# A change to a kernel

A Trainium2 kernel in Tile. Each change is traced through the code before it is run; then its result is given, and at the end why.

## The inputs

From the reference program:

~~~python
kernel_name = 'mk_xattn_ffn_d1_seqx_r4_3b9cda'
~~~

The reference program's inputs, by name, type and shape:

~~~text
x: float32 [8, 256, 512]
ctx_2048: float32 [8, 256, 512]
mask_Bx1x2048_fk1: float32 [8, 1, 512]
L0_xattn_Wq: float32 [256, 256]
L0_xattn_bq: float32 [256]
L0_xattn_Wk: float32 [256, 256]
L0_xattn_bk: float32 [256]
L0_xattn_Wv: float32 [256, 256]
L0_xattn_bv: float32 [256]
L0_ffn_router_w: float32 [8, 512]
L0_ffn_shared_gate: float32 [352, 512]
L0_ffn_shared_up: float32 [352, 512]
L0_ffn_shared_down: float32 [512, 352]
L0_ffn_w_gate: float32 [8, 352, 512]
L0_ffn_w_up: float32 [8, 352, 512]
L0_ffn_w_down: float32 [8, 512, 352]
~~~

## The kernel

This version passes the check below.

~~~python
from collections import deque
from contextlib import ExitStack
import concourse.bass as bass
import concourse.tile as tile
from concourse import mybir
from concourse.masks import make_identity, make_upper_triangular
from concourse._compat import with_exitstack
F32 = mybir.dt.float32
BF16 = mybir.dt.bfloat16
I32 = mybir.dt.int32
AF = mybir.ActivationFunctionType
ALU = mybir.AluOpType
AX = mybir.AxisListType
PSUM = bass.MemoryType.PSUM
P = 128
B, C, T = 8, 256, 512
HEADS, HD = 16, 16
E, I = 8, 352
NKC = T // P
ICH = [(0, 128), (128, 128), (256, 96)]
ECH = [(0, 128), (128, 128), (I - 128, 128)]
BIG = 1.0e6
EPS = 1e-5
NG = 4
NSTEP = 4
NB = B - 1
NS = 2 * B - 1
ROWS = NS * P
NOWHERE = 1 << 20
NT = 2 * NS + E - 1
@with_exitstack
def xattn_ffn_kernel(
    ctx: ExitStack,
    tc: tile.TileContext,
    x: bass.AP,
    src: bass.AP,
    mask: bass.AP,
    Wq: bass.AP,
    bq: bass.AP,
    Wk: bass.AP,
    bk: bass.AP,
    Wv: bass.AP,
    bv: bass.AP,
    router_w: bass.AP,
    shared_gate: bass.AP,
    shared_up: bass.AP,
    shared_down: bass.AP,
    w_gate: bass.AP,
    w_up: bass.AP,
    w_down: bass.AP,
    out: bass.AP,
):
    nc = tc.nc
    ctx.enter_context(tc.manual_schedule())
    def pool(name, bufs, **kw):
        return ctx.enter_context(tc.tile_pool(name=name, bufs=bufs, **kw))
    const = pool("const", 1)
    wts = pool("wts", 1)
    one = pool("one", 1)
    two = pool("two", 2)
    three = pool("three", 3)
    four = pool("four", 4)
    five = pool("five", 5)
    six = pool("six", 6)
    dram = pool("dram", 1, space=bass.MemoryType.DRAM)
    ps_s = pool("ps_s", 1, space=PSUM)
    ps_av = pool("ps_av", 1, space=PSUM)
    ps_m = pool("ps_m", 2, space=PSUM)
    ring = deque([1, 2, 0])
    def bank(shape, dt, name, own=False):
        ring.rotate(-1)
        i = 0 if own else ring[-1]
        if i == 0:
            return ps_m.tile(shape, dt, tag="long", name=name, bufs=1)
        if i in (3, 4):
            return ps_s.tile(shape, dt, tag=f"s{i - 2}", name=name)
        if i == 5:
            return ps_av.tile(shape, dt, tag="av", name=name)
        return ps_m.tile(shape, dt, tag="mm", name=name)
    turn = [0]
    def evacuate(dst, ps):
        turn[0] ^= 1
        if turn[0]:
            nc.vector.tensor_copy(dst, ps)
        else:
            nc.scalar.copy(dst, ps)
    S = {}
    def load_batch(b, queues=None):
        q1, q2 = queues or (nc.sync, nc.sync)
        xt = two.tile([P, 2, T], F32, tag="x", name=f"x{b}")
        q1.dma_start(out=xt, in_=x[b].rearrange("(h p) t -> p h t", p=P))
        mb = one.tile([P, T], F32, tag="mb", name=f"mb{b}")
        q2.dma_start(out=mb, in_=mask[b, 0].partition_broadcast(P))
        ct = one.tile([P, 2, T], F32, tag="ctx", name=f"ctx{b}")
        q1.dma_start(out=ct, in_=src[b].rearrange("(h p) t -> p h t", p=P))
        S[b] = {"x": xt, "mb": mb, "ctx": ct}
    def load_square(W, queue=nc.scalar):
        nat = five.tile([P, 2, C], F32, tag="acc", name="wnat")
        queue.dma_start(out=nat, in_=W.rearrange("(o p) c -> p o c", p=P))
        return nat
    S[0] = {
        "x": two.tile([P, 2, T], F32, tag="x", name="x0"),
        "mb": one.tile([P, T], F32, tag="mb", name="mb0"),
        "ctx": one.tile([P, 2, T], F32, tag="ctx", name="ctx0"),
    }
    mrow = three.tile([1, T], F32, tag="e", name="mrow")
    bflat = three.tile([2 * NG, 4, HD], F32, tag="e", name="bflat")
    rnat = three.tile([E, T], F32, tag="e", name="rnat")
    nc.sync.dma_start(out=mrow, in_=mask[0])
    wq_nat = load_square(Wq)
    for i in range(2):
        nc.sync.dma_start(out=S[0]["x"][:, i, :], in_=x[0, i * P : i * P + P, :])
    for side, bias in enumerate((bq, bk)):
        nc.scalar.dma_start(
            out=bflat[NG * side : NG * side + NG], in_=bias.rearrange("(c j d) -> c j d", j=4, d=HD)
        )
    wk_nat = load_square(Wk)
    for i in range(2):
        nc.sync.dma_start(out=S[0]["ctx"][:, i, :], in_=src[0, i * P : i * P + P, :])
    wv_nat = load_square(Wv, nc.sync)
    nc.sync.dma_start(out=rnat, in_=router_w)
    ident = const.tile([P, P], F32, name="ident")
    make_identity(nc, ident)
    rowis = const.tile([P, 32], F32, name="rowis")
    nc.vector.tensor_reduce(rowis, ident.rearrange("p (j r) -> p r j", j=4), AX.X, ALU.add)
    alpha = const.tile([P, 2, 2, NG // 2], F32, name="alpha")
    beta = const.tile([P, 2, 2], F32, name="beta")
    mine = const.tile([P, 2], F32, name="mine")
    mhalf = const.tile([P, 1], F32, name="mhalf")
    nc.gpsimd.memset(mhalf, -0.5)
    ones = const.tile([1, P], F32, name="ones")
    nc.gpsimd.memset(ones, 1.0)
    rank = const.tile([P, E], F32, name="rank")
    identb = const.tile([P, P], BF16, name="identb")
    before = const.tile([P, P], BF16, name="before")
    onesb = const.tile([P, P], BF16, name="onesb")
    base0 = const.tile([P, E], F32, name="base0")
    upto = const.tile([P, E, E], F32, name="upto")
    eights = const.tile([P, 8], F32, name="eights")
    thirds = const.tile([P, 3], F32, name="thirds")
    ncol = const.tile([P, 1], F32, name="ncol")
    tv = const.tile([P, NT], F32, name="tv")
    place0 = const.tile([P, 2, 2], F32, name="place0")
    HZ = []
    for i in range(2):
        HZ.append(const.tile([P, I], BF16, name=f"hz{i}"))
    bvb = const.tile([P, C], F32, name="bvb")
    NM = []
    for i in range(2):
        nm = const.tile([P, NSTEP, P], F32, name=f"nm{i}")
        NM.append(nm)
    xs = dram.tile([P * P, T], BF16, name="xs")
    whose = dram.tile([E * ROWS + P, 2], F32, name="whose")
    gu16 = dram.tile([E, 2, I, T], BF16, name="gu16")
    d16 = dram.tile([E, T, I], BF16, name="d16")
    zs = dram.tile([2 * ROWS, T], BF16, name="zs")
    ACC = [[dram.tile([P, T], F32, name=f"accd{b}_{tt}") for tt in range(2)] for b in range(NB - 1)]
    scattered = {}
    def scatter(to, rows, what, **bounds):
        i = nc.gpsimd.indirect_dma_start(
            to[:, :], bass.IndirectOffsetOnAxis(ap=rows, axis=0), what, None, **bounds
        ).ins
        before = scattered.setdefault(to.name, [])
        for j in before:
            tc.declare_no_dep(i, j, reason="no row is written twice")
        before.append(i)
    terms = const.tile([P, 2, 2, NG // 2], F32, name="terms")
    odd = const.tile([P, 2], F32, name="odd")
    def row_terms():
        nc.vector.tensor_reduce(odd, rowis.rearrange("p (r a) -> p a r", a=2), AX.X, ALU.add)
        nc.vector.memset(terms, 0.0)
        for a in range(2):
            r = HD * (1 - a)
            R0, R1, R2 = (rowis[:, r + i : r + i + 1] for i in range(3))
            nc.vector.tensor_reduce(mine[:, a : a + 1], rowis[:, HD * a : HD * a + HD], AX.X, ALU.add)
            nc.vector.tensor_scalar(beta[:, 0, a : a + 1], R0, -BIG, None, ALU.mult)
            nc.vector.tensor_add(beta[:, 1, a : a + 1], R0, R1)
            for R, big in ((R1, -BIG), (R0, BIG)):
                nc.vector.scalar_tensor_tensor(
                    terms[:, 0, a], R.to_broadcast([P, 2]), big, terms[:, 0, a], ALU.mult, ALU.add
                )
            nc.vector.tensor_sub(terms[:, 1, a], terms[:, 1, a], R1.to_broadcast([P, 2]))
            nc.vector.tensor_add(beta[:, 1, a : a + 1], beta[:, 1, a : a + 1], R2)
    bnat = const.tile([2 * NG, 4, 2, HD], F32, name="bnat")
    def bias_terms():
        for a in range(2):
            nc.scalar.mul(bnat[:, :, a, :], bflat, odd[: 2 * NG, a : a + 1])
        pt = ps_m.tile([P, 2, NG // 2, 2], F32, tag="long", name="pt", bufs=1)
        nc.tensor.transpose(
            pt.rearrange("p s c a -> p (s c a)"), bnat.rearrange("r j a d -> r (j a d)"), ident[: 2 * NG, : 2 * NG]
        )
        def spread_out():
            of = lambda side: pt[:, side].rearrange("p c a -> p a c")
            nc.vector.scalar_tensor_tensor(alpha[:, 0], of(0), 0.25, terms[:, 0], ALU.mult, ALU.add)
            nc.vector.tensor_add(alpha[:, 1], of(1), terms[:, 1])
        return spread_out
    WqT = wts.tile([P, 2, 2, 4, 2, HD], F32, name="WqT")
    WkT = wts.tile([P, 2, 2, 4, 2, HD], F32, name="WkT")
    WvT = wts.tile([P, 2, C], F32, name="WvT")
    def turn_square(nat, pool, tag):
        pt = pool.tile([P, 2, 2, P], F32, tag=tag, name="pt")
        for kc in range(2):
            for oh in range(2):
                nc.tensor.transpose(pt[:, kc, oh, :], nat[:, oh, kc * P : (kc + 1) * P], ident)
        return pt.rearrange("p k o c -> p k (o c)")
    guT = wts.tile([P, E, 2, NKC, I], BF16, name="guT")
    dT = wts.tile([P, E, 3, T], BF16, name="dT")
    sguT = wts.tile([P, 2, NKC, I + E], F32, name="sguT")
    sdT = wts.tile([P, 3, T], F32, name="sdT")
    def turn_router():
        nat = rnat
        pt = ps_m.tile([P, NKC, E], F32, tag="mm", name="pt")
        for kc in range(NKC):
            nc.tensor.transpose(pt[:, kc, :], nat[:, kc * P : (kc + 1) * P], ident[:E, :E])
        nc.scalar.copy(sguT[:, 1, :, I:], pt)
    def weight_thunks():
        def up_rows(W, dst, ic):
            i0, n = ICH[ic]
            nat = five.tile([P, T], F32, tag="acc", name="wnat")
            nc.sync.dma_start(out=nat[:n, :], in_=W[i0 : i0 + n, :])
            def go():
                pt = ps_m.tile([P, NKC, P], F32, tag="mm", name="pt")
                for kc in range(NKC):
                    nc.tensor.transpose(pt[:, kc, :n], nat[:n, kc * P : (kc + 1) * P], ident[:n, :n])
                nc.scalar.copy(dst[:, :, i0 : i0 + n], pt[:, :, :n])
            return go
        def down_rows(W, dst, hc):
            nat = five.tile([P, I], F32, tag="acc", name="wnat")
            nc.sync.dma_start(out=nat, in_=W[hc * P : (hc + 1) * P, :])
            def go():
                pt = ps_m.tile([P, 3, P], F32, tag="mm", name="pt")
                for ic, (i0, n) in enumerate(ICH):
                    nc.tensor.transpose(pt[:n, ic, :], nat[:, i0 : i0 + n], ident)
                cols = slice(hc * P, (hc + 1) * P)
                nc.scalar.copy(dst[:, 0:2, cols], pt[:, 0:2, :])
                nc.scalar.copy(dst[: ICH[2][1], 2, cols], pt[: ICH[2][1], 2, :])
            return go
        def of(gate, up, down, gu, d):
            for m, W in ((0, gate), (1, up)):
                for ic in range(3):
                    yield lambda W=W, m=m, ic=ic: up_rows(W, gu[:, m], ic)
            for hc in range(NKC):
                yield lambda hc=hc: down_rows(down, d, hc)
        todo = list(of(shared_gate, shared_up, shared_down, sguT, sdT))
        ahead = deque()
        def one_more():
            while todo and len(ahead) < 4:
                ahead.append(todo.pop(0)())
            ahead.popleft()()
        return [(0.5, one_more)] * len(todo)
    def expert_weights():
        flat = lambda t: t.rearrange("a c -> (a c)").rearrange("(n m) -> n m", n=16)
        def cast(e, i):
            W, to = ((w_gate, gu16[e, 0]), (w_up, gu16[e, 1]), (w_down, d16[e]))[i]
            nc.gpsimd.dma_start(out=flat(to), in_=flat(W[e]))
        def turned(e, i):
            if i < 2:
                nc.sync.dma_start_transpose(out=guT[:, e, i], in_=gu16[e, i])
            else:
                nc.sync.dma_start_transpose(out=dT[:, e, 0:2], in_=d16[e, :, : 2 * P])
                nc.sync.dma_start_transpose(out=dT[:, e, 2], in_=d16[e, :, I - P :])
                nc.gpsimd.memset(dT[: 3 * P - I, e, 2], 0.0)
        return [[lambda e=e, i=i, f=f: f(e, i) for e in range(E) for i in range(3)] for f in (cast, turned)]
    def norm_stats(row):
        mv = four.tile([P, 2], F32, tag="mv", name="mv")
        st = two.tile([P, 6], F32, tag="st", name="st")
        nc.vector.bn_stats(st, row)
        nc.vector.bn_aggr(mv, st)
        ve = two.tile([P, 1], F32, tag="ve", name="ve")
        nc.vector.tensor_scalar(ve, mv[:, 1:2], EPS, None, ALU.add)
        rs = four.tile([P, 1], F32, tag="rs", name="rs")
        nc.gpsimd.tensor_tensor(rs, ve, mhalf, ALU.pow)
        return mv, rs
    def mask_context(b, engine=nc.gpsimd):
        s = S[b]
        for i in range(2):
            engine.tensor_mul(s["ctx"][:, i, :], s["ctx"][:, i, :], s["mb"])
    def start_stats(b, i):
        s = S[b]
        s["stats", i] = norm_stats(s["x"][:, i, :])
    def start_norm(b, engine):
        s = S[b]
        s["xm"] = xm = one.tile([P, 2, T], F32, tag="xm", name=f"xm{b}")
        for i in range(2):
            mv, rs = s["stats", i]
            engine.tensor_scalar(xm[:, i, :], s["x"][:, i, :], mv[:, 0:1], rs, ALU.subtract, ALU.mult)
        for i in range(2):
            engine.tensor_mul(xm[:, i, :], xm[:, i, :], s["mb"])
    def project_v(b, only):
        if only == 0:
            V = two.tile([P, 4, HEADS // 2, 3, HD], F32, tag="V", name=f"V{b}")
            nc.gpsimd.memset(V[:, :, :, 1, :].rearrange("p s h d -> p (s h) d"), 1.0)
            S[b]["V"] = V
        V = S[b]["V"]
        ct = S[b]["ctx"]
        by_pair = lambda t: t.rearrange("p (h o d) -> p o h d", o=2, d=HD)
        for sc in (only,):
            ps = ps_m.tile([P, C], F32, tag="mm", name="psv")
            for kc in range(2):
                nc.tensor.matmul(
                    ps, ct[:, kc, sc * P : (sc + 1) * P], WvT[:, kc, :], start=(kc == 0), stop=(kc == 1)
                )
            for odd in range(2):
                nc.vector.scalar_tensor_tensor(
                    V[:, sc, :, 2 * odd, :],
                    by_pair(bvb)[:, odd], mcol[:, b * 4 + sc : b * 4 + sc + 1], by_pair(ps)[:, odd],
                    ALU.mult, ALU.add,
                )
    QK = {}
    EXTRA = {}
    def extra_rows(G, side, engine, which=(0, 1)):
        b, g = divmod(G, NG)
        if True:
            for a in which:
                t = three.tile([P, T], F32, tag="extra", name=f"extra{side}_{G + a}")
                at, be = alpha[:, side, a, g // 2 : g // 2 + 1], beta[:, side, a : a + 1]
                if engine is nc.scalar:
                    nc.scalar.activation(t, S[b]["mb"], AF.Identity, bias=be, scale=at)
                else:
                    engine.tensor_scalar(t, S[b]["mb"], at, be, ALU.mult, ALU.add)
                EXTRA[G + a, side] = t
    def project_qk(G, side, by_parts=False):
        b, g = divmod(G, NG)
        W, rhs = ((WqT, S[b]["xm"]), (WkT, S[b]["ctx"]))[side]
        ps = ps_m.tile([P, T], F32, tag="mm", name="psk" if side else "psq")
        def product(kc):
            nc.tensor.matmul(
                ps, W[:, kc, g // 2].rearrange("p j a d -> p (j a d)"), rhs[:, kc, :],
                start=(kc == 0), stop=(kc == 1),
            )
        def rows(a):
            t = four.tile([P, T], F32, tag="qk"[side], name=f"{'qk'[side]}{G + a}")
            nc.vector.scalar_tensor_tensor(
                t, ps, mine[:, a : a + 1], EXTRA.pop((G + a, side)), ALU.mult, ALU.add
            )
            QK.setdefault(G + a, []).append(t)
        if by_parts:
            return product, rows
        for i in range(2):
            product(i)
        for a in range(2):
            rows(a)
    def row_max(G, tci, half, tag="s1", later=False):
        q, k = QK[G]
        ps = ps_s.tile([P, 2, T], F32, tag=tag, name=tag)
        for jj in range(2):
            r = slice(32 * (2 * half + jj), 32 * (2 * half + jj) + 32)
            nc.tensor.matmul(ps[:, jj, :], q[r, tci * P : (tci + 1) * P], k[r, :], start=True, stop=True)
        c0 = 64 * half + HD * (1 - G % 2) + 2
        best = lambda: nc.vector.reduce_max(NM[G % 2][:, tci, c0 : c0 + 33 : 32], ps, axis=AX.X)
        if later:
            return best
        best()
    def take_max(G):
        q, _ = QK[G]
        ps = ps_m.tile([P, T], F32, tag="mm", name="psn")
        for tci in range(NSTEP):
            nc.tensor.transpose(ps[:, tci * P : (tci + 1) * P], NM[G % 2][:, tci, :], ident)
        nc.vector.tensor_sub(q, q, ps)
    ET = {}
    def exp_scores(G, sc, half, tag="s2"):
        q, k = QK[G]
        if (G, sc) not in ET:
            ET[G, sc] = {}
        ps = ps_s.tile([P, 2, T], F32, tag=tag, name="s2")
        for jj in range(2):
            r = slice(32 * (2 * half + jj), 32 * (2 * half + jj) + 32)
            nc.tensor.matmul(ps[:, jj, :], k[r, sc * P : (sc + 1) * P], q[r, :], start=True, stop=True)
        e = three.tile([P, 2, T], F32, tag="e", name="e")
        nc.scalar.activation(e, ps, AF.Exp)
        ET[G, sc][half] = e
    AVT = {}
    def attend(G, sc):
        b, g = divmod(G, NG)
        V = S[b]["V"]
        if sc == 0:
            AVT[G] = ps_av.tile([P, T], F32, tag="av", name="av")
        et = ET.pop((G, sc))
        for j in (2, 3, 0, 1):
            nc.tensor.matmul(
                AVT[G][32 * j : 32 * j + 32, :],
                V[:, sc, 2 * g + j // 2, j % 2 : j % 2 + 2, :].rearrange("p o d -> p (o d)"),
                et[j // 2][:, j % 2, :],
                start=(sc == 0),
                stop=(sc == NSTEP - 1),
            )
    UT = {}
    def divide_copy(G):
        u = one.tile([P, T], F32, tag="u", name=f"u{G}")
        nc.scalar.copy(u, AVT.pop(G))
        UT[G] = u
    OT = {}
    def divide(G):
        b, g = divmod(G, NG)
        u = UT.pop(G)
        ps = ps_m.tile([P, NSTEP, P], F32, tag="mm", name="psd")
        for tci in range(NSTEP):
            nc.tensor.transpose(ps[:, tci, :], u[:, tci * P : (tci + 1) * P], ident)
        if g % 2 == 0:
            OT[b, g // 2] = one.tile([P, NSTEP, 2, 4, HD], F32, tag="O", name=f"O{G}")
        blocks = ps.rearrange("p c (h k d) -> p (c h) k d", k=4, d=HD)
        rd = two.tile([P, 2 * NSTEP, 2, 1], F32, tag="rd16", name="rd")
        nc.vector.reciprocal(rd[:, :, :, 0], blocks[:, :, 1:3, 0])
        m = mcol[:, 4 * b : 4 * b + 4].rearrange("p (c o) -> p c o", o=1)
        by_c = rd.rearrange("p (c h) o x -> p c (h o x)", h=2)
        nc.vector.tensor_mul(by_c, by_c, m.to_broadcast([P, NSTEP, 4]))
        for o in range(2):
            nc.vector.tensor_mul(
                OT[b, g // 2][:, :, g % 2, o::2, :],
                ps.rearrange("p c (h k d) -> p c h k d", k=4, d=HD)[:, :, :, 3 * o, :],
                rd.rearrange("p (c h) o x -> p c h o x", h=2)[:, :, :, o, :].to_broadcast([P, NSTEP, 2, HD]),
            )
    def residual(b, tt):
        s = S[b]
        ps = ps_m.tile([P, T], F32, tag="mm", name="psx")
        O = OT.pop((b, tt)).rearrange("p c g j d -> p c (g j d)")
        for tci in range(NSTEP):
            nc.tensor.transpose(ps[:, tci * P : (tci + 1) * P], O[:, tci, :], ident)
        acc = five.tile([P, T], F32, tag="acc", name=f"acc{b}_{tt}")
        nc.vector.tensor_add(acc, s["x"][:, tt, :], ps)
        s["acc", tt] = acc
    def token_stats(b, tt):
        S[b]["tstats", tt] = norm_stats(S[b]["acc", tt])
    def token_norm(b, tt, engine=nc.gpsimd):
        s = S[b]
        acc = s["acc", tt]
        mv, rs = s.pop(("tstats", tt))
        xn = one.tile([P, T], F32, tag="rd", name="xn")
        engine.tensor_scalar(xn, acc, mv[:, 0:1], rs, ALU.subtract, ALU.mult)
        engine.tensor_add(acc, acc, xn)
        s["xn", tt] = xn
    LATE = {}
    def late(tag, n=4):
        if tag not in LATE:
            LATE[tag] = one.tile([P, n, T], BF16, tag=tag, name="late_" + tag)
        return LATE[tag]
    def turn_tokens(b, tt):
        s = S[b]
        xn = s.pop(("xn", tt))
        if tt == 0:
            s["xT"] = two.tile([P, NKC, C], F32, tag="xT", name=f"xT{b}")
        ps = ps_m.tile([P, NKC, P], F32, tag="mm", name="pst")
        for kc in range(NKC):
            nc.tensor.transpose(ps[:, kc, :], xn[:, kc * P : (kc + 1) * P], ident)
        cols = slice(tt * P, (tt + 1) * P)
        nc.scalar.copy(s["xT"][:, :, cols], ps)
        if (b, tt) == (B - 1, 1):
            s["xTb"] = late("xm")[:, 0, :].rearrange("p (k n) -> p k n", n=P)
            nc.vector.tensor_copy(s["xTb"], ps)
        else:
            s["xnb", tt] = two.tile([P, T], BF16, tag="xnb", name="xnb")
            (nc.vector if b == B - 1 else nc.gpsimd).tensor_copy(s["xnb", tt], xn)
    def route(b, tts=(0, 1)):
        n = len(tts)
        sm = lambda nm, k=E: one.tile([P, n, k], F32, tag=f"r{n}_" + nm, name=nm)
        wide = lambda t: t.to_broadcast([P, n, E])
        rank2 = rank.rearrange("p (o e) -> p o e", o=1).to_broadcast([P, n, E])
        both = one.tile([P, 2, n, E], F32, tag=f"r{n}_hit", name="hit")
        t = {}
        def logits():
            ps = ps_m.tile([P, n, E], F32, tag="mm", name="psr")
            for i, tt in enumerate(tts):
                cols = slice(tt * P, (tt + 1) * P)
                if "logT" in S[b]:
                    nc.tensor.transpose(ps[:, i, :], S[b]["logT"][:, cols], ident[:E, :E])
                else:
                    for kc in range(NKC):
                        nc.tensor.matmul(
                            ps[:, i, :], S[b]["xT"][:, kc, cols], sguT[:, 1, kc, I:],
                            start=(kc == 0), stop=(kc == NKC - 1),
                        )
            t["w"] = sm("w")
            nc.vector.tensor_copy(t["w"], ps)
        def shift():
            w, m = t["w"], sm("m", 1)
            nc.vector.reduce_max(m[:, :, 0], w, axis=AX.X)
            nc.vector.tensor_sub(w, w, wide(m))
            nc.scalar.activation(w, w, AF.Exp)
        def weights():
            w, m = t["w"], sm("m", 1)
            nc.vector.reduce_sum(m[:, :, 0], w, axis=AX.X)
            nc.vector.reciprocal(m, m)
            nc.vector.tensor_mul(w, w, wide(m))
        def pick(i):
            left = t["w"] if i == 0 else t["left"]
            best = sm("best", 1)
            t[i] = hit = both[:, i]
            nc.vector.reduce_max(best[:, :, 0], left, axis=AX.X)
            nc.vector.tensor_tensor(hit, left, wide(best), ALU.is_equal)
            nc.vector.tensor_mul(hit, hit, rank2)
        def first(i):
            first, hit = sm("first", 1), t[i]
            nc.vector.reduce_max(first[:, :, 0], hit, axis=AX.X)
            nc.vector.tensor_tensor(hit, hit, wide(first), ALU.is_equal)
            if i == 0:
                t["left"] = sm("left")
                nc.vector.scalar_tensor_tensor(t["left"], hit, -2.0, t["w"], ALU.mult, ALU.add)
        def combine():
            nc.vector.tensor_add(t[0], t[0], t[1])
            comb16 = one.tile([P, n, E], BF16, tag=f"r{n}_comb16", name="comb16")
            nc.vector.tensor_mul(comb16, t["w"], t[0])
            S[b]["comb"] = comb = sm("comb")
            nc.vector.tensor_scalar(comb, comb16, 0.5, None, ALU.mult)
        def of_choice(x):
            return x.rearrange("p (o t) e -> p o t e", o=1).to_broadcast([P, 2, n, E])
        def share():
            w16 = one.tile([P, n, E], BF16, tag=f"r{n}_comb16", name="comb16")
            nc.vector.tensor_copy(w16, t["w"])
            part = one.tile([P, 2, n, E], F32, tag=f"r{n}_part", name="part")
            nc.vector.scalar_tensor_tensor(part, both, 0.5, of_choice(w16), ALU.mult, ALU.mult)
            t["who"] = who = two.tile([P, 2, n, 2], F32, tag=f"r{n}_who", name="who")
            nc.vector.reduce_sum(who[:, :, :, 1], part, axis=AX.X)
            nc.vector.tensor_scalar(
                who[:, :, :, 0], place0[:, :, tts[0] : tts[0] + n], float(b * C), None, ALU.add
            )
            t["h16"] = h16 = one.tile([P, n, E], BF16, tag=f"r{n}_h16", name="h16")
            nc.vector.tensor_add(h16, t[0], t[1])
        def count():
            h16 = t["h16"]
            ps = ps_m.tile([P, n + 1, E], F32, tag="mm", name="psc")
            for i in range(n + 1):
                for j in range(min(i + 1, n)):
                    nc.tensor.matmul(
                        ps[:, i], before if i == j else onesb, h16[:, j], start=(j == 0), stop=(j == min(i, n - 1))
                    )
            start = NEXT[0]
            t["row"] = row = sm("row")
            nc.vector.tensor_tensor(
                row, ps[:, :n], start.rearrange("p (o e) -> p o e", o=1).to_broadcast([P, n, E]), ALU.add
            )
            NEXT[0] = two.tile([P, E], F32, tag="r_next", name="next")
            nc.vector.tensor_add(NEXT[0], start, ps[:, n])
        def place():
            part = one.tile([P, 2, n, E], F32, tag=f"r{n}_part", name="part")
            nc.vector.tensor_mul(part, both, of_choice(t["row"]))
            pos = one.tile([P, 2, n], F32, tag=f"r{n}_pos", name="pos")
            nc.vector.reduce_sum(pos, part, axis=AX.X)
            at = two.tile([P, 2, n], I32, tag=f"r{n}_at", name="at")
            nc.vector.tensor_copy(at, pos)
            for i, tt in enumerate(tts):
                for c in range(2):
                    scatter(xs, at[:, c, i : i + 1], S[b]["xnb", tt][:, :])
                    scatter(whose, at[:, c, i : i + 1], t["who"][:, c, i])
        ends = [combine] if (b, tts) == (B - 1, (1,)) else [share, count, place]
        return [
            (0.0, go) for go in (
                logits, shift, weights, lambda: pick(0), lambda: first(0), lambda: pick(1), lambda: first(1), *ends
            )
        ]
    PACKED = (NT + 7) // 8
    THIRDS = (NT + 2) // 3
    NEXT = [base0]
    M = {}
    def expert_map():
        sm = lambda nm, n: one.tile([P] + n, F32, tag="m_" + nm, name=nm)
        t = {}
        row8 = lambda x: x.rearrange("p (o e) -> p o e", o=1)
        col = lambda x: x.rearrange("p (n o) -> p n o", o=1)
        def tiles():
            n = t["n"] = sm("n", [E])
            nc.vector.tensor_sub(n, NEXT[0], base0)
            full = sm("wide", [E, NS])
            thr = row8(tv[:, :NS]).to_broadcast([P, E, NS])
            nc.vector.tensor_scalar(n, n, 1.0 / P, None, ALU.mult)
            nc.vector.tensor_tensor(full, col(n).to_broadcast([P, E, NS]), thr, ALU.is_gt)
            nc.vector.reduce_sum(n, full, axis=AX.X)
        def ends():
            part = sm("part", [E, E])
            nc.vector.tensor_mul(part, upto, row8(t["n"]).to_broadcast([P, E, E]))
            t["end"] = end = sm("end", [E])
            nc.vector.reduce_sum(end, part, axis=AX.X)
            t["shift"] = shift = sm("shift", [E])
            nc.vector.tensor_sub(shift, end, t["n"])
            nc.vector.scalar_tensor_tensor(shift, shift, float(P), base0, ALU.mult, ALU.subtract)
        def experts():
            t["past"] = past = sm("wide", [NT, E - 1])
            nc.vector.tensor_tensor(
                past, row8(t["end"][:, : E - 1]).to_broadcast([P, NT, E - 1]),
                col(tv).to_broadcast([P, NT, E - 1]), ALU.is_le,
            )
            e = sm("e", [PACKED, 8])
            nc.vector.memset(e, 0.0)
            nc.vector.reduce_sum(e.rearrange("p a i -> p (a i)")[:, :NT], past, axis=AX.X)
            nc.vector.tensor_mul(e, e, row8(eights).to_broadcast([P, PACKED, 8]))
            M["e"] = ei = one.tile([P, PACKED], I32, tag="m_ei", name="ei")
            p = sm("p", [PACKED])
            nc.vector.reduce_sum(p, e, axis=AX.X)
            nc.vector.tensor_copy(ei, p)
        def rows():
            step = sm("step", [E - 1])
            nc.vector.tensor_sub(step, t["shift"][:, 1:], t["shift"][:, : E - 1])
            past = t["past"]
            nc.vector.tensor_mul(past, past, row8(step).to_broadcast([P, NT, E - 1]))
            r3 = sm("r", [THIRDS, 3])
            nc.vector.memset(r3, 0.0)
            r = M["r"] = r3.rearrange("p a i -> p (a i)")[:, :NT]
            nc.vector.reduce_sum(r, past, axis=AX.X)
            nc.vector.scalar_tensor_tensor(r, tv, float(P), r, ALU.mult, ALU.subtract)
            nc.vector.tensor_scalar(r, r, float(E * ROWS), None, ALU.min)
            packed = sm("r3", [THIRDS, 3])
            nc.vector.tensor_mul(packed, r3, row8(thirds).to_broadcast([P, THIRDS, 3]))
            p = sm("p3", [THIRDS])
            nc.vector.reduce_sum(p, packed, axis=AX.X)
            M["row"] = ri = one.tile([P, THIRDS], I32, tag="m_ri", name="ri")
            nc.vector.tensor_copy(ri, p)
        return [(0.0, f) for f in (tiles, ends, experts, rows)]
    def expert_tiles():
        XT, HT = {}, {}
        AHEAD = 3
        ROW, EIGHT = [], []
        def fetch(t):
            if t >= NT:
                return
            if t == 0:
                ROW.extend(numbers(M["row"], THIRDS, mybir.EngineType.SP, P**3 - 1))
            v = ROW[t // 3]
            row = (v // P ** (t % 3)) % P * P if t % 3 else v % P * P
            XT[t] = late("ctx")[:, t % 4, :].rearrange("p (k n) -> p k n", n=P)
            nc.sync.dma_start_transpose(out=XT[t], in_=xs[bass.ds(row, P), :])
        def whom():
            n = E * NS + 1
            rows = one.tile([P, P, 2], F32, tag="m_rows", name="rows")
            nc.sync.dma_start(out=rows[:n], in_=whose.rearrange("(n p) w -> n p w", p=P))
            pick = one.tile([P, NT], F32, tag="m_pick", name="pick")
            nc.vector.tensor_scalar(pick[:n], M["r"][:n], ncol[:n], None, ALU.is_equal)
            def go():
                ps = bank([P, 2, NT], F32, "pwho")
                for w in range(2):
                    nc.tensor.matmul(ps[:, w], rows[:n, :, w], pick[:n], start=True, stop=True)
                M["to"] = to = one.tile([P, NT], I32, tag="m_to", name="to")
                nc.vector.tensor_copy(to, ps[:, 0])
                M["weight"] = weight = one.tile([P, NT], F32, tag="m_weight", name="weight")
                nc.vector.tensor_copy(weight, ps[:, 1])
            M["whom"] = go
        flat = lambda W: W.rearrange("p e a b c -> p (e a b c)" if len(W.shape) == 5 else "p e a b -> p (e a b)")
        GU, DN = (2 * NKC * I, flat(guT)), (3 * T, flat(dT))
        FIRST = {}
        def numbers(what, n, engine, top):
            why = "experts and rows are bounded where they are counted"
            _, v = nc.values_load_multi_w_load_instructions(
                what[0:1, 0:n], engines=(engine,), min_val=0, max_val=top,
                skip_runtime_bounds_check_because=why,
            )
            return v
        def experts():
            EIGHT.extend(numbers(M["e"], PACKED, mybir.EngineType.PE, 8**8 - 1))
        def weights_of(t, W, n, at):
            per, cols = W
            if t >= NT:
                at += (t - NT) * per
                return cols[:, at : at + n]
            if (t, per) not in FIRST:
                v, i = EIGHT[t // 8], t % 8
                first = nc.tensor.to_reg(((v // 8**i) % 8 if i else v % 8) * per)
                FIRST[t, per] = nc.tensor.snap(
                    first, min_val=0, max_val=(E - 1) * per, guaranteed_mod_val=0, out_of_modulus=per
                )
            return cols[:, bass.ds(FIRST[t, per] + at, n)]
        def gate_up_of(t):
            xT = XT.pop(t) if t < NT else S[B - 1]["xTb"]
            pg = bank([P, I], F32, "eg")
            pu = bank([P, I], F32, "eu")
            for m, ps in ((0, pg), (1, pu)):
                for kc in range(NKC):
                    nc.tensor.matmul(
                        ps, xT[:, kc, :], weights_of(t, GU, I, (m * NKC + kc) * I),
                        start=(kc == 0), stop=(kc == NKC - 1),
                    )
            th = two.tile([P, I], F32, tag="th", name="eth")
            nc.scalar.activation(th, pg, AF.Tanh, scale=0.5)
            nc.vector.scalar_tensor_tensor(HZ[t % 2], th, 1.0, pu, ALU.add, ALU.mult)
            fetch(t + AHEAD)
        def turn_h(t):
            ps = bank([P, 3, P], BF16 if t < NT else F32, "pht")
            for ic, (i0, n) in enumerate(ECH):
                h = HZ[t % 2][:, i0 : i0 + n]
                if t < NT:
                    nc.tensor.transpose(ps[:, ic, :], h, identb)
                else:
                    nc.tensor.matmul(ps[:, ic, :], h, M["diag"][:, t - NT, :], start=True, stop=True)
            HT[t] = two.tile([P, 3, P], BF16, tag="hT", name="hT")
            if t < NT:
                evacuate(HT[t], ps)
            else:
                nc.scalar.copy(HT[t], ps)
        def down_of(t):
            ht = HT.pop(t)
            if t == NT:
                M["sum"] = bank([P, T], F32, "sum", True)
            ps = bank([P, T], F32, "ey") if t < NT else M["sum"]
            for ic in range(3):
                nc.tensor.matmul(
                    ps, ht[:, ic, :], weights_of(t, DN, T, ic * T),
                    start=(t <= NT and ic == 0), stop=(t in (t if t < NT else -1, NT + E - 1) and ic == 2),
                )
            if t < NT:
                y = (late("mb", 2)[:, t % 5, :] if t % 5 < 2 else late("xm")[:, t % 5 - 1, :])
                nc.scalar.activation(y, ps, AF.Copy, scale=M["weight"][:, t : t + 1])
                scatter(zs, M["to"][:, t : t + 1], y, bounds_check=2 * ROWS - 1, oob_is_err=False)
        def stream(first, end):
            todo = []
            for t in range(first, end + 2):
                if t < end:
                    todo.append((1.3, lambda t=t: gate_up_of(t)))
                if first + 2 <= t:
                    todo.append((0.7, lambda t=t: down_of(t - 2)))
                if first + 1 <= t <= end:
                    todo.append((0.2, lambda t=t: turn_h(t - 1)))
            return todo
        def weighted():
            M["diag"] = diag = one.tile([P, E, P], BF16, tag="u", name="diag")
            for e in range(E):
                nc.vector.tensor_scalar(diag[:, e, :], identb, S[B - 1]["comb"][:, 0, e : e + 1], None, ALU.mult)
        def added():
            acc = S[B - 1]["acc", 1]
            nc.vector.tensor_add(acc, acc, M["sum"])
        return lambda: [fetch(t) for t in range(AHEAD)], whom, experts, weighted, stream(0, NT + E), added
    def give_back():
        halves = [(b, tt) for b in range(B) for tt in range(2)][:NS]
        room = deque(
            [four.tile([P, T], F32, tag=tag, name="again") for tag in "qk" for _ in range(3)]
        )
        for _ in range(3):
            e = three.tile([P, 2, T], F32, tag="e", name="again2")
            room.extend(e[:, i, :] for i in range(2))
        byrow = zs.rearrange("(c r) t -> r c t", c=2)
        Z = {}
        for i in range(2):
            z = two.tile([P, 3, 2, T], BF16, tag="V", name="z3")
            Z.update((3 * i + j, z[:, j]) for j in range(3))
        def again(b, tt):
            S[b]["acc", tt] = a = room.popleft()
            nc.gpsimd.dma_start(out=a, in_=ACC[b][tt])
        def results(n):
            if n not in Z:
                Z[n] = three.tile([P, 2, T], BF16, tag="extra", name="z")
            nc.sync.dma_start(out=Z[n], in_=byrow[n * P : (n + 1) * P])
        def add(n, c):
            b, tt = halves[n]
            a = S[b]["acc", tt]
            nc.vector.tensor_add(a, a, Z[n][:, c, :])
            if c == 1 and b < B - 1:
                nc.gpsimd.dma_start(out=out[b, tt * P : (tt + 1) * P, :], in_=a)
        n = range(NS)
        return (
            deque(lambda of=of: again(*of) for of in halves[: 2 * (NB - 1)]),
            deque(lambda i=i: results(i) for i in n), deque(lambda i=i, c=c: add(i, c) for i in n for c in range(2)),
        )
    def shared_units(b, own):
        s, t = S[b], {}
        n = ICH[2][1]
        more = E if b < B - 1 else 0
        def product(ps, m, ic, more=0):
            i0, n = ICH[ic]
            return [
                lambda kc=kc: nc.tensor.matmul(
                    ps, sguT[:, m, kc, i0 : i0 + n + more], s["xT"][:, kc, :], start=(kc == 0), stop=(kc == NKC - 1)
                )
                for kc in range(NKC)
            ]
        def gate():
            th = two.tile([P, 2, C], F32, tag="th", name="th")
            nc.scalar.activation(th, t[0], AF.Tanh, scale=0.5)
            t["th"] = th
        def first():
            nc.vector.scalar_tensor_tensor(t["h"][:, 0:2, :], t["th"], 1.0, t[1], ALU.add, ALU.mult)
        def rest(m):
            if m == 0:
                t["h"] = one.tile([P, 3, C], F32, tag="hs", name="h")
                t["gu"] = bank([P, 2, C], F32, "pgu", own)
                return product(t["gu"][:n, m, :], m, 2)
            return product(t["gu"][: n + more, m, :], m, 2, more)
        def last():
            th = two.tile([P, C], F32, tag="th", name="th")
            nc.scalar.activation(th[:n, :], t["gu"][:n, 0, :], AF.Tanh, scale=0.5)
            nc.vector.scalar_tensor_tensor(t["h"][:n, 2, :], th[:n, :], 1.0, t["gu"][:n, 1, :], ALU.add, ALU.mult)
            if more:
                s["logT"] = logT = one.tile([E, C], F32, tag="logT", name="logT")
                nc.scalar.copy(logT, t["gu"][n : n + E, 1, :])
        def part(m, ic):
            if ic == 0:
                t[m] = bank([P, 2, C], F32, "pg" if m == 0 else "pu", own)
            return product(t[m][:, ic, :], m, ic)
        def fine(begin, end=None):
            todo = []
            def go(kc):
                if kc == 0:
                    todo.extend(begin())
                todo[kc]()
                if kc == NKC - 1 and end:
                    end()
            return [(0.43, lambda kc=kc: go(kc)) for kc in range(NKC)]
        def down(tt, ic):
            i0, n = ICH[ic]
            if ic == 0:
                t["y"] = bank([P, T], F32, "psy", own)
            nc.tensor.matmul(
                t["y"], t["h"][:n, ic, tt * P : (tt + 1) * P], sdT[:n, ic, :], start=(ic == 0), stop=(ic == 2)
            )
            if ic == 2:
                acc = s["acc", tt]
                nc.vector.scalar_tensor_tensor(acc, t["y"], 0.5, acc, ALU.mult, ALU.add)
                if b < NB - 1:
                    nc.sync.dma_start(out=ACC[b][tt], in_=acc)
                if b == B - 1:
                    nc.sync.dma_start(out=out[b, tt * P : (tt + 1) * P, :], in_=acc)
        return (
            fine(lambda: rest(0)) + fine(lambda: rest(1), last)
            + fine(lambda: part(0, 0)) + fine(lambda: part(0, 1), gate)
            + fine(lambda: part(1, 0)) + fine(lambda: part(1, 1), first)
            + [(0.86, lambda tt=tt, ic=ic: down(tt, ic)) for tt in range(2) for ic in range(3)]
        )
    last = B * NG
    LEAD = 2
    STEPS = 8 * NG
    SHARED = [
        (8, 1), (9, 3), (10, 1), (11, 3),
        (13, 3), (15, 3), (16, 1), (21, 1),
        (24, 1), (26, 1), (27, 1), (28, 1), (29, 4),
        (31, 2), (STEPS, 1), (STEPS + 5, 2), (STEPS + 7, 1),
    ]
    SOONER = [
        (8, 2), (9, 2), (10, 1), (11, 3),
        (13, 1), (15, 2), (17, 2), (19, 2), (21, 1), (23, 2), (25, 2), (26, 1), (27, 1), (28, 1), (29, 1),
    ]
    def spread(plan, items, at):
        items = [go for _, go in items]
        for n, count in at:
            while len(plan) <= n:
                plan.append([])
            for _ in range(count):
                plan[n].append(items.pop(0))
        assert not items
    def busy(n):
        for _ in range(n):
            nc.tensor.transpose(idle, ident, ident)
    idle = ps_av.tile([P, P], F32, tag="av", name="idle")
    def square(nat, dst, scale, *where):
        pt = turn_square(nat, *where)
        for kc in range(2):
            for a in range(2):
                by_row = pt[:, kc, :].rearrange("p (c a j d) -> p c a j d", c=2, a=2, j=4)[:, :, a]
                at = dst[:, kc, :, :, a, :]
                if scale == 1.0:
                    nc.scalar.copy(at, by_row)
                else:
                    nc.scalar.mul(at, by_row, scale)
    s0 = S[0]
    s0["xm"] = one.tile([P, 2, T], F32, tag="xm", name="xm0")
    def shifted(i):
        mv, rs = s0["stats", i]
        nc.vector.scalar_tensor_tensor(
            s0["xm"][:, i, :], s0["x"][:, i, :], mv[:, 0:1], s0["mb"], ALU.subtract, ALU.mult
        )
    def scaled(i):
        nc.scalar.mul(s0["xm"][:, i, :], s0["xm"][:, i, :], s0["stats", i][1])
    row_terms()
    busy(8)
    ps = ps_m.tile([P, T], F32, tag="mm", name="psm")
    nc.tensor.matmul(ps, ones, mrow, start=True, stop=True)
    nc.scalar.copy(s0["mb"], ps)
    busy(7)
    start_stats(0, 0)
    shifted(0)
    square(wq_nat, WqT, 0.25, ps_s, "s2")
    spread_out = bias_terms()
    busy(8)
    start_stats(0, 1)
    scaled(0)
    spread_out()
    shifted(1)
    square(wk_nat, WkT, 1.0, ps_s, "s1")
    busy(6)
    extra_rows(0, 0, nc.scalar, (0,))
    nc.vector.tensor_scalar(s0["xm"][:, 1, :], s0["xm"][:, 1, :], s0["stats", 1][1], None, ALU.mult)
    mask_context(0, nc.vector)
    q_part, q_rows = project_qk(0, 0, True)
    k_part, k_rows = project_qk(0, 1, True)
    q_part(0)
    busy(4)
    q_part(1)
    wv = turn_square(wv_nat, ps_s, "s2")
    extra_rows(0, 1, nc.scalar, (0,))
    q_rows(0)
    for kc in range(2):
        k_part(kc)
    k_rows(0)
    busy(8)
    nc.scalar.copy(WvT, wv)
    extra_rows(0, 0, nc.scalar, (1,))
    extra_rows(0, 1, nc.scalar, (1,))
    q_rows(1)
    for nm in NM:
        nc.gpsimd.memset(nm, 0.0)
    for e in range(E):
        nc.gpsimd.memset(rank[:, e : e + 1], float(E - e))
    nc.gpsimd.tensor_copy(identb, ident)
    make_upper_triangular(nc, before, 1.0, diag=False)
    nc.gpsimd.memset(onesb, 1.0)
    nc.gpsimd.memset(upto, 0.0)
    for e in range(E):
        nc.gpsimd.memset(base0[:, e : e + 1], float(ROWS * e))
        nc.gpsimd.memset(upto[:, e, : e + 1], 1.0)
    for i in range(8):
        nc.gpsimd.memset(eights[:, i : i + 1], float(8**i))
    for i in range(3):
        nc.gpsimd.memset(thirds[:, i : i + 1], float(P ** (i - 1)))
    nc.gpsimd.iota(ncol, [[0, 1]], channel_multiplier=P, allow_small_or_imprecise_dtypes=True)
    nc.gpsimd.iota(tv, [[1, NT]], channel_multiplier=0, allow_small_or_imprecise_dtypes=True)
    nc.gpsimd.iota(place0, [[ROWS, 2], [P, 2]], channel_multiplier=1, allow_small_or_imprecise_dtypes=True)
    mnat = five.tile([B * 4, P], F32, tag="acc", name="mnat")
    nc.sync.dma_start(out=mnat, in_=mask.rearrange("b o (c p) -> (b o c) p", p=P))
    mcol = const.tile([P, B * 4], F32, name="mcol")
    nc.sync.dma_start(out=bvb, in_=bv.partition_broadcast(P))
    weights = weight_thunks()
    for r in range(8):
        row_max(0, r // 2, r % 2, ("s1", "s2")[r % 2])
        if r % 2:
            weights.pop(0)[1]()
        else:
            busy(1 if r else 0)
        if r == 0:
            k_rows(1)
            pt = ps_m.tile([P, B * 4], F32, tag="long", name="pt", bufs=1)
            nc.tensor.transpose(pt, mnat, ident[: B * 4, : B * 4])
            nc.scalar.copy(mcol, pt)
        elif r == 1:
            turn_router()
    best = row_max(1, 0, 0, "s1", True)
    busy(2)
    take_max(0)
    best()
    project_v(0, 0)
    casts, turns = expert_weights()
    V_AT = [(2, 5), (2, 7), (3, 1), (3, 3)]
    blank = two.tile([P, T], BF16, tag="xnb", name="blank")
    nc.gpsimd.memset(blank, 0.0)
    nobody = five.tile([P, E * NS + 1, 2], F32, tag="acc", name="nobody")
    nc.gpsimd.memset(nobody, float(NOWHERE))
    def clear(e):
        rows = ROWS if e < E - 1 else ROWS + P
        nc.sync.dma_start(
            out=xs[e * ROWS : e * ROWS + rows, :].rearrange("(n p) t -> p n t", p=P),
            in_=blank.rearrange("p (o t) -> p o t", o=1).to_broadcast([P, rows // P, T]),
        )
        if e == 0:
            nc.sync.dma_start(out=whose.rearrange("(p n) w -> p n w", p=P), in_=nobody)
    FFN = {4: residual, 5: token_stats, 6: token_norm, 7: turn_tokens}
    later = []
    extra_rows(2, 0, nc.gpsimd)
    for b in range(B):
        plan = later + [[] for _ in range(STEPS - len(later))]
        if b == 0:
            spread(plan, [(1.0, lambda e=e: clear(e)) for e in range(E)], [(16 + 2 * e, 1) for e in range(E)])
            spread(plan, weights, [(11, 1), (13, 1), (15, 1), (27, 1), (29, 1), (31, 1)])
        if 1 <= b <= 4:
            for n in range(6):
                plan[5 * n + 1].append(casts.pop(0))
        if 2 <= b <= 5:
            for n in range(6):
                plan[5 * n + 3].append(turns.pop(0))
        if 0 < b:
            short = route(b - 1)
        if 0 < b < B - 1:
            spread(plan, short, [(n, 1) for n in (12, 13, 14, 15, 16, 17, 18, 20, 21, 22)])
            spread(plan, shared_units(b - 1, True), SHARED)
        elif b == B - 1:
            spread(plan, short, [(12, 2), (13, 2), (14, 2), (15, 2), (16, 1), (17, 1)])
            units = shared_units(b - 1, True)
            spread(plan, units[:24], SOONER)
            units = units[24:]
            sorted_last = route(b, (0,)) + expert_map()
            fetch, whom, experts, weighted, tiles, added = expert_tiles()
            spread(plan, sorted_last, [(23, 1), (24, 1), (25, 2), (26, 3), (27, 2), (28, 2), (29, 2), (30, 1)])
            plan[30] += [whom, fetch]
        later = plan[STEPS:]
        plan = plan[:STEPS]
        for g in range(NG):
            G = NG * b + g
            for h in range(8):
                st, half = divmod(h, 2)
                short = G == 0 and h < 6
                R = 8 * (G + 1) + h + LEAD - short
                if (G or h) and R // 8 < last:
                    row_max(R // 8, (R % 8) // 2, R % 2)
                exp_scores(G, st, half if short else 1 - half, "s2" if R // 8 < last else ("s1", "s2")[h % 2])
                if G == 0 and h == 0:
                    row_max(1, 0, 1)
                if half == 0 and st > 0:
                    attend(G, st - 1)
                if G > 0 and h == 0:
                    attend(G - 1, NSTEP - 1)
                    divide_copy(G - 1)
                if h == 8 - LEAD and G + 1 < last:
                    take_max(G + 1)
                if G > 0:
                    pb, pg = divmod(G - 1, NG)
                    if h == 1 + pg % 2:
                        divide(G - 1)
                    if pg % 2 == 1:
                        if b == pb == B - 1 and h == 5:
                            token_norm(pb, 0, nc.vector)
                        elif h + (b == pb == B - 1) in FFN:
                            FFN[h + (b == pb == B - 1)](pb, pg // 2)
                if g == 0 and h == 6 and b + 1 < B:
                    load_batch(b + 1)
                if g == 1 and h == 0 and b + 1 < B:
                    mask_context(b + 1)
                if g == 1 and h in (2, 3) and b + 1 < B:
                    start_stats(b + 1, h - 2)
                if g == 1 and h == 5 and b + 1 < B:
                    start_norm(b + 1, nc.gpsimd)
                if b == 0 and g == 0 and h in (0, 5, 7):
                    project_v(0, (0, 5, 7).index(h) + 1)
                if (g, h) in V_AT and b + 1 < B:
                    project_v(b + 1, V_AT.index((g, h)))
                if g % 2 == 1 and h == 7 and G + 3 < last:
                    extra_rows(G + 3, 0, nc.gpsimd)
                if g % 2 == 0 and h == 1 and G + 2 < last:
                    extra_rows(G + 2, 1, nc.gpsimd)
                if g % 2 == 0 and h in (1, 3) and G + 2 < last:
                    project_qk(G + 2, h // 2)
                for go in plan[8 * g + h]:
                    go()
                if G == 0 and h == 5:
                    row_max(1, 3, 1)
    tiles, units = deque(tiles), deque(units)
    def some(todo, n):
        for _ in range(min(n, len(todo))):
            todo.popleft()[1]()
    attend(last - 1, NSTEP - 1)
    divide_copy(last - 1)
    ring.extend([3, 4, 5])
    some(units, 2)
    divide(last - 1)
    some(units, 1)
    residual(B - 1, 1)
    token_stats(B - 1, 1)
    experts()
    some(units, 3)
    some(tiles, 3)
    M["whom"]()
    token_norm(B - 1, 1, nc.vector)
    some(tiles, 3)
    turn_tokens(B - 1, 1)
    short = deque(route(B - 1, (1,)) + [(0.0, weighted)])
    again, results, adds = give_back()
    n = 2
    while n <= NT:
        some(tiles, 3)
        n += 1
        if n >= 4:
            some(short, 1)
        if n % 3 == 0 and again:
            again.popleft()()
    assert not short and not again
    todo = shared_units(B - 1, False)
    todo = list(tiles) + [(0.0, added)] + [
        (sum(us for us, _ in todo[i : i + n]), lambda fs=todo[i : i + n]: [f() for _, f in fs])
        for i, n in [(4 * k, 4) for k in range(6)] + [(24, 3), (27, 3)]
    ]
    done, due = 0.0, 6.5
    ring.remove(0)
    for i, (us, go) in enumerate(todo):
        go()
        done += us
        if i == 0:
            for _ in range(9):
                results.popleft()()
        while adds and done > due:
            due += 0.82
            adds.popleft()()
            if results and len(adds) % 2 == 0:
                results.popleft()()
        if i == len(todo) - 3:
            while adds:
                adds.popleft()()
_INS = [
    "x", "ctx_2048", "mask_Bx1x2048_fk1",
    "L0_xattn_Wq", "L0_xattn_bq", "L0_xattn_Wk", "L0_xattn_bk", "L0_xattn_Wv", "L0_xattn_bv",
    "L0_ffn_router_w", "L0_ffn_shared_gate", "L0_ffn_shared_up", "L0_ffn_shared_down",
    "L0_ffn_w_gate", "L0_ffn_w_up", "L0_ffn_w_down",
]
_OUTS = [((B, C, T), "float32")]
def kernel(**inputs):
    import numpy as _np
    import concourse.bacc as _bacc
    import concourse.tile as _tile
    from concourse import mybir as _mybir
    from concourse.bass_utils import run_bass_kernel_spmd as _run
    nc = _bacc.Bacc("TRN2", target_bir_lowering=False, num_devices=1)
    arrays, args = {}, []
    for name in _INS:
        a = _np.ascontiguousarray(inputs[name])
        arrays[f"in_{name}_dram"] = a
        args.append(nc.dram_tensor(f"in_{name}_dram", a.shape, _mybir.dt.from_np(a.dtype), kind="ExternalInput").ap())
    for i, (shape, dtype) in enumerate(_OUTS):
        dt = _mybir.dt.from_np(_np.dtype(dtype))
        args.append(nc.dram_tensor(f"out_{i}_dram", shape, dt, kind="ExternalOutput").ap())
    with _tile.TileContext(nc) as tc:
        xattn_ffn_kernel(tc, *args)
    r = _run(nc, [arrays], core_ids=[0])
    got = tuple(r.results[0][f"out_{i}_dram"] for i in range(len(_OUTS)))
    return got[0]
~~~

## The check

Each version is built for the chip and then run in the instruction-level simulator with its race detector on. The run must end, and the outputs must be finite and agree with the reference within bounds. A version can fail by a data race, a semaphore race, a deadlock, NaN or inf, wrong values, a read of memory that it has not written, or a refusal by the build. The simulator fills memory that was never written with NaN and refuses most reads of bytes that still belong to an earlier tile. Tile gives a tile its slot at its first write; tiles of one tag take their slots in the order in which the code first writes them, while other ready work may be reordered; a deadlock over slots is found when the kernel is built.

## Change 1, to the kernel above

~~~diff
--- before.py
+++ after.py
@@ -1024,6 +1024,7 @@
                     go()
                 if G == 0 and h == 5:
                     row_max(1, 3, 1)
+                    busy(3)
     tiles, units = deque(tiles), deque(units)
     def some(todo, n):
         for _ in range(min(n, len(todo))):
~~~

### Trace

1. Diff, single hunk. After `row_max(1, 3, 1)`, under `if G == 0 and h == 5:`, the line `busy(3)` is added. It issues three more `nc.tensor.transpose(idle, ident, ident)`. Touched: the PSUM tile `idle` (pool `ps_av`, tag `av`), a read of `ident`, and the TensorE stream. No shape, index or hand-written semaphore changes.

2. Legality of the operands. `idle` is `[P, P]` F32, 512 bytes per partition, which fits one 2 KiB bank. `ident` is a `const` tile in SBUF, filled by `make_identity` at the start and never rewritten. The same call form runs in the prologue with `busy(8)`, `busy(7)`, `busy(6)`, `busy(4)`. The operands are therefore sound, and `ident` holds data.

3. How often the line runs. G = NG * b + g, so G == 0 only for b = 0, g = 0; h == 5 occurs once there. Three transposes are added in total, with no middle or last trip.

4. Who owns tag `av`? `ps_av = pool("ps_av", 1, space=PSUM)` gives one slot. Before the batch loop, the only tile of that tag to be written is `idle`; its last write in the old code is `busy(2)` just before `take_max(0)`. The next tile is made in `attend`: `if sc == 0: AVT[G] = ps_av.tile([P, T], F32, tag="av", name="av")`. The `bank` function can also use tag `av`, but only for ring value 5, which is added after the batch loop.

5. When is `AVT[0]` first written? Run G = 0 by hand with `st, half = divmod(h, 2)`:
   - h = 0: st = 0, half = 0; `half == 0 and st > 0` is false.
   - h = 1: half = 1; no attend.
   - h = 2: st = 1, half = 0; `attend(0, 0)` creates `AVT[0]` and its matmuls write it, j = 2 first.
   - h = 4: `attend(0, 1)`.
   - h = 5: half = 1; the added `busy(3)` writes `idle`.
   - h = 6: `attend(0, 2)`; then G = 1, h = 0 does `attend(0, 3)` and `divide_copy(0)`.
   So the new writes to `idle` come after `AVT[0]`'s first write in code order, and in the middle of its accumulation group.

6. Does `AVT[0]` simply take the slot at h = 2 and get overwritten at h = 5? A tile's release depends on all of its accessors, and `busy(3)` is now among the accessors of `idle`. With one slot, the first matmul of `attend(0, 0)` needs the release of `idle`, and that release needs the three transposes written at h = 5. The corruption reading (a `first_mm` clearing bits in AVT's bank) thus does not come about, since both tiles cannot hold the slot together.

7. Can the transposes run before `attend(0, 0)`? Their data depend only on `ident` and earlier writes of `idle`, so no data edge forces them late. The order does: `ctx.enter_context(tc.manual_schedule())` sets the issue order by hand, and both pieces are TensorE work. The Trainium skill states that MATMULs start and complete in program order on TensorE; only LDWEIGHTS is pulled ahead. With the written order kept, the matmul of h = 2 stands ahead of the transposes of h = 5 while waiting for a release that follows them. That is a cycle on one engine. The body of `manual_schedule` is not printed; a scheduler free to hoist the three ready transposes would dissolve the cycle.

8. Could another copy of `idle` rescue it? `idle = ps_av.tile(...)` is executed once, before the loop, and `busy` closes over that name; no fresh tile is made at h = 5. The reference is to the old tile.

9. Remaining neighbours. `row_max(1, 3, 1)` uses tag `s1` in `ps_s`, and `take_max(1)` at h = 6 uses tag `mm`; neither shares slot `av`. Tile generates the semaphores, so no hand-kept count shifts.

10. Weighing. The one finding is the slot wait: `AVT[0]` at h = 2 waits on `idle`, whose last use now lies at h = 5 on the same in-order engine. The forecast is a deadlock over the single `av` slot, found at build time. The remaining doubt is whether the builder hoists the transposes or reports the stale tile in another way.

Verdict before the run: it deadlocks (chance of passing: 8 in 100).

### Result

The version deadlocked.

~~~text
DeadlockException: Deadlock detected!
Tile ctx1_586 (needed by I-587, InstDMACopy from kernel.py::95) is waiting for a slot of tag 'ctx' of pool 'one' (bufs=1); all of that tag's slots are held by ctx0_94.
Tile av_508 (needed by I-509, InstMatmult from kernel.py::380) is waiting for a slot of tag 'av' (without tag= or offset=, a tile's tag is its name) of pool 'ps_av' (bufs=1); all of that tag's slots are held by idle_169.
If the tiles on a line above must be live at the same time, raise bufs= for their tag or give some of them another tag.
  line 1101, in kernel: with _tile.TileContext(nc) as tc:
~~~

## Trying a fix

Steps 5 to 7 found this fault: av_508 is `AVT[0]`, and idle_169 holds the single `av` slot; ctx1_586 merely queues behind the stall. The repair must give the three transposes another PSUM tile. Tag `long` is unused between `mcol`'s `pt` and batch 1.

~~~diff
--- before.py
+++ after.py
@@ -1025,4 +1025,5 @@
                 if G == 0 and h == 5:
                     row_max(1, 3, 1)
+                    idle = ps_m.tile([P, P], F32, tag="long", name="idle", bufs=1)
                     busy(3)
     tiles, units = deque(tiles), deque(units)
~~~

`busy` reads the rebound name `idle`, so the old tile ends its use at `busy(2)` and `AVT[0]` can take `av`. The new tile needs 512 bytes in the existing `long` bank, so the total stays at eight banks. Its predecessor `pt` is released by the copy into `mcol`; the next user, `pgu`, comes in batch 1 after the transposes. The remaining risk is a shift in scheduling elsewhere, which seems small. Chance of passing: 95 in 100.

The patched version passed the check.

The run confirms that the build no longer stops over `av` and that the outputs agree with the reference; the patched version was not run on a chip. The patch cures the fault and keeps all three transposes. It gives up only the shared target: they now write the bank of tag `long`, so `pgu` of batch 1 also waits for their release. No other printed call of `busy` follows `attend(0, 0)`.

## Why change 1 failed

The rule is that a slot is freed only after all accessors of its tile. Under a manual schedule, an instruction on an in-order engine therefore cannot wait for a slot whose release needs a later instruction of that engine. The first half comes from the description of Tile's releases, the second from `tc.manual_schedule()`, under which TensorE keeps the written order.

Before the change, the last write of `idle` was the `busy(2)` ahead of `take_max(0)`, so it preceded `attend(0, 0)`.

On a chip. The build stops while the instructions are being ordered, so no program exists and nothing reaches a chip.

The trace in hindsight. Steps 4 to 7 decided it, and they hold: they give the one slot, the visits at h = 2 and h = 5, and the release behind all accessors.

Step 7 left open what the unprinted body of `manual_schedule` does; the result settles that the three ready transposes were not hoisted. Step 10's doubt about another kind of report is settled too.

The trace did not foresee the `ctx` line of the message. That line is likely a consequence: `load_batch(1)` at h = 6 needs the slot of `ctx0`, which `project_v(0, 3)` still reads at h = 7. The patched version leaves that reuse as it was and passes, so it was no second fault.

To carry over. When an added instruction writes an old tile of a one-slot tag, find the first write of the next tile of that tag. If the added instruction must come after that write, the slot wait cannot end. Here both sit on one in-order engine under a manual schedule; a chain of waits through other engines would close the same cycle.
